# A change to a kernel

A Trainium2 kernel in Tile for eight cores. Each change is traced through the code before it is run; then its result is given, and at the end why.

## The inputs

From the reference program:

~~~python
kernel_name = 'mk_xattn_ffn_d1_seqx_r4_418a57'
~~~

The reference program's inputs, by name, type and shape, before any split over the cores:

~~~text
x: bfloat16 [16, 256, 512]
ctx_2048: bfloat16 [16, 256, 512]
L0_ffn_w_gate: bfloat16 [2048, 512]
L0_ffn_w_up: bfloat16 [2048, 512]
L0_ffn_w_down: bfloat16 [512, 2048]
~~~

## The kernel

This version passes the check below.

~~~python
from contextlib import ExitStack
from concourse import bass, mybir
from concourse.libnrt import (
    PhysicalAddress,
    get_dma_mask_from_physical,
    logical_to_physical_core_id,
)
from concourse.masks import make_identity
AF = mybir.ActivationFunctionType
AL = mybir.AluOpType
AX = mybir.AxisListType
BF = mybir.dt.bfloat16
F32 = mybir.dt.float32
I32 = mybir.dt.int32
POOL = mybir.EngineType.Pool
SP = mybir.EngineType.SP
PE = mybir.EngineType.PE
ACT = mybir.EngineType.Activation
DVE = mybir.EngineType.DVE
D = 512
HEADS = 16
HD = 32
SCALE = HD ** -0.5
EPS = 1e-5
K2_LIMIT = (80.0 / (SCALE * 512.0 ** 0.5)) ** 2
def input_shard_spec():
    a = ("core_a", "core_b", "hbm")
    return {
        "x": (a, None, None),
        "ctx_2048": (a, None, None),
        "L0_ffn_w_gate": (a, None),
        "L0_ffn_w_up": (a, None),
        "L0_ffn_w_down": (None, a),
    }
def kernel(tc, ins, outs):
    nc = tc.nc
    x, ctx = ins["x"], ins["ctx_2048"]
    wg, wu, wd = ins["L0_ffn_w_gate"], ins["L0_ffn_w_up"], ins["L0_ffn_w_down"]
    out = outs[0]
    groups = [list(range(8))]
    with (
        tc.sbuf_pool(name="const", bufs=1) as cp,
        tc.sbuf_pool(name="work", bufs=2) as wp,
        tc.psum_pool(name="small", bufs=2) as ps,
        ExitStack() as opened,
    ):
        xa = cp.tile([128, 2, 2, D], BF, name="xa")
        xs = [xa[:, :, b, :] for b in range(2)]
        cs = [cp.tile([128, 2, D], BF, name=f"cs{b}") for b in range(2)]
        wgs = cp.tile([128, 2, D], BF, name="wgs")
        wus = cp.tile([128, 2, D], BF, name="wus")
        wds = cp.tile([128, 4, 256], BF, name="wds")
        by_hand = tc.manual_schedule(engines={PE, ACT, DVE, POOL, SP})
        by_hand.__enter__()
        nc.scalar.preload_act_table_set("natural_log_exp_and_others")
        nc.sync.dma_start(out=xs[0][:, 0, :], in_=x[0, 0:128, :])
        nc.scalar.dma_start(out=xs[0][:, 1, :], in_=x[0, 128:256, :])
        nc.sync.dma_start(out=cs[0][:, 0, :], in_=ctx[0, 0:128, :])
        nc.sync.dma_start(out=cs[0][:, 1, :], in_=ctx[0, 128:256, :])
        for i in range(2):
            nc.sync.dma_start(out=wgs[:, i, :], in_=wg[i * 128 : (i + 1) * 128, :])
            nc.sync.dma_start(out=wus[:, i, :], in_=wu[i * 128 : (i + 1) * 128, :])
        nc.sync.dma_start(out=xs[1][:], in_=x[1].rearrange("(t p) d -> p t d", p=128))
        nc.sync.dma_start(out=cs[1][:], in_=ctx[1].rearrange("(t p) d -> p t d", p=128))
        ident = cp.tile([128, 128], BF, name="ident")
        make_identity(nc, ident[:])
        eps = cp.tile([128, 2], F32, name="eps")
        nc.gpsimd.memset(eps[:], EPS)
        minus_half = cp.tile([128, 2], F32, name="minus_half")
        nc.gpsimd.memset(minus_half[:], -0.5)
        tri = cp.tile([128, 128], BF, name="tri")
        nc.gpsimd.memset(tri[:], 1.0)
        nc.gpsimd.affine_select(
            out=tri[:], in_=tri[:], pattern=[[1, 128]], compare_op=AL.is_ge,
            fill=0.0, base=0, channel_multiplier=-1,
        )
        qTa = cp.tile([128, 8, 256], BF, name="qTa")
        kTa = cp.tile([128, 8, 256], BF, name="kTa")
        qT = [qTa[:, 4 * b : 4 * b + 4, :] for b in range(2)]
        kT = [kTa[:, 4 * b : 4 * b + 4, :] for b in range(2)]
        kda = cp.tile([128, 3, 8, 256], BF, name="kda")
        vaa = cp.tile([128, 2, 2 * HEADS, HD + 1], BF, name="vaa")
        va = [vaa[:, :, HEADS * b : HEADS * (b + 1), :] for b in range(2)]
        for b in range(2):
            nc.gpsimd.memset(va[b][:, :, :, HD : HD + 1], 1.0)
        early = ExitStack()
        pb = early.enter_context(tc.psum_pool(name="scores", bufs=2))
        pe = early.enter_context(tc.psum_pool(name="early", bufs=1))
        wm = pe.tile([128, 128], F32, name="wm")
        def warm(n):
            for _ in range(n):
                nc.tensor.matmul(wm[:], lhsT=ident[:], rhs=ident[:], start=True, stop=True)
        warm(22)
        def stats(ag, src):
            st = wp.tile([128, 6], F32, name="st", tag="st", bufs=4)
            nc.vector.bn_stats(out=st[:], in_=src)
            nc.vector.bn_aggr(out=ag, in_=st[:])
        def rstd(rs, var):
            n = var.shape[-1]
            nc.gpsimd.tensor_tensor(out=rs, in0=var, in1=eps[:, 0:n], op=AL.add)
            nc.gpsimd.tensor_tensor(out=rs, in0=rs, in1=minus_half[:, 0:n], op=AL.pow)
        def rstd_act(rs, var):
            nc.scalar.activation(out=rs, in_=var, func=AF.Ln, bias=eps[:, 0:1])
            nc.scalar.activation(out=rs, in_=rs, func=AF.Exp, scale=-0.5)
        def normalize(dst, src, ag, rs):
            nc.vector.tensor_scalar(
                out=dst, in0=src, scalar1=ag[:, 0:1], scalar2=rs, op0=AL.subtract, op1=AL.mult
            )
        def transpose(p, src, t):
            for k in range(4):
                nc.tensor.transpose(
                    p[:, k, t * 128 : (t + 1) * 128], src[:, k * 128 : (k + 1) * 128], ident[:]
                )
        xn = [cp.tile([128, 2, D], BF, name=f"xn{b}") for b in range(2)]
        sq0 = [cp.tile([128, 4, 128], BF, name=f"sq0{t}") for t in range(2)]
        sq1 = cp.tile([128, 4, 256], BF, name="sq1")
        k2 = cp.tile([128, 3], F32, name="k2")
        esc = cp.tile([128, 3], F32, name="esc")
        kb = cp.tile([128, 128], BF, name="kb")
        nc.gpsimd.memset(kb[:], 0.0)
        ones = cp.tile([128, 4], BF, name="ones")
        nc.gpsimd.memset(ones[:], 0.0)
        for h in range(4):
            nc.gpsimd.memset(ones[32 * h : 32 * h + 32, h : h + 1], 1.0)
        ag1 = [cp.tile([128, 2, 2], F32, name="ag0"), None]
        rs1 = [cp.tile([128, 2], F32, name=f"rs{b}") for b in range(2)]
        agx = cp.tile([128, 3, 2], F32, name="agx")
        rv = cp.tile([128, 3], F32, name="rv")
        ag1[1] = agx[:, 0:2, :]
        stx = [cp.tile([128, 6], F32, name=f"stx{t}") for t in range(2)]
        def values(b):
            nc.gpsimd.tensor_copy(
                out=va[b][:, :, :, 0:HD],
                in_=cs[b][:].rearrange("p t (h d) -> p t h d", d=HD),
            )
        def pad_keys():
            nc.gpsimd.memset(kda[:].bitcast(F32), 0.0)
            for h in range(1, 4):
                r = slice(32 * h, 32 * h + 32)
                nc.gpsimd.tensor_copy(out=kda[r, h - 1, :, :], in_=kTa[r, :, :])
        mg = [cp.tile([128, 1024], BF, name=f"mg{i}") for i in range(3)]
        eg = [cp.tile([128, 8, 1024], BF, name=f"eg{i}") for i in range(3)]
        def weight_piece(pool, i):
            p = pool.tile([128, 1024], BF, name="tpw", tag="sm")
            for j in range(8):
                if i < 2:
                    src = (wgs, wus)[j // 4][:, i, (j % 4) * 128 : (j % 4 + 1) * 128]
                else:
                    src = wds[:, j % 4, (j // 4) * 128 : (j // 4 + 1) * 128]
                nc.tensor.transpose(p[:, j * 128 : (j + 1) * 128], src, ident[:])
            return p
        x1a = cp.tile([128, 2, 2, D], F32, name="x1a")
        x1 = [x1a[:, c % 2, c // 2, :] for c in range(4)]
        nT = cp.tile([128, 4, 512], BF, name="nT")
        hid = cp.tile([128, 16, 512], BF, name="hid")
        def by_head(ap):
            return ap.rearrange("p (g h d) -> p h g d", h=4, d=HD)
        def scores(pb, c, u):
            b, t = divmod(c, 2)
            st = pb.tile([128, 2, 4, 128], F32, name="stt", tag="sc")
            for s in range(2):
                h, kb = (2 * u + s, 0) if t == 0 else (u, s)
                r = slice(32 * h, 32 * h + 32)
                q = slice(t * 128, t * 128 + 128)
                k = slice(kb * 128, kb * 128 + 128)
                for g in range(4):
                    lhsT, rhs = kT[b][r, g, k], qT[b][r, g, q]
                    nc.tensor.matmul(st[:, s, g, :], lhsT=lhsT, rhs=rhs, start=True, stop=True)
            return st
        def exps(c, st):
            pt = wp.tile([128, 2, 4, 128], BF, name="pt", tag="pt", bufs=4)
            nc.scalar.activation(out=pt[:], in_=st[:], func=AF.Exp, scale=esc[:, min(c, 2) : min(c, 2) + 1])
            return pt
        def mask_dve(ap):
            nc.vector.tensor_tensor(
                out=ap, in0=ap, in1=tri[:].unsqueeze(1).to_broadcast([128, 4, 128]), op=AL.mult
            )
        def mask_pool(ap):
            nc.gpsimd.affine_select(
                out=ap, in_=ap, pattern=[[0, 4], [1, 128]], compare_op=AL.is_ge,
                fill=0.0, base=0, channel_multiplier=-1,
            )
        def masks(c, pt):
            if c % 2 == 0:
                mask_dve(pt[:, 0])
            mask_pool(pt[:, 1])
        def weighted(c, u, pt):
            b, t = divmod(c, 2)
            n = 2 - t
            po = ps.tile([128, n, 4, HD + 1], F32, name="po", tag="sm")
            for s in range(2):
                for g in range(4):
                    h = 2 * u + s if t == 0 else u
                    nc.tensor.matmul(
                        po[:, s * (1 - t), g, :], lhsT=pt[:, s, g, :],
                        rhs=va[b][:, s * t, 4 * g + h, :],
                        start=t == 0 or s == 0, stop=t == 0 or s == 1,
                    )
            return po
        def weighted_t1(c, u, pt):
            b = c // 2
            po = ps.tile([128, 1, 4, HD + 1], F32, name="po", tag="sm")
            for g in range(4):
                for s in range(2):
                    nc.tensor.matmul(
                        po[:, 0, g, :], lhsT=pt[:, s, g, :], rhs=va[b][:, s, 4 * g + u, :],
                        start=s == 0, stop=s == 1,
                    )
            return po
        def divided(c, po):
            n = 2 - c % 2
            rc = wp.tile([128, n, 4], F32, name="rc", tag="rc")
            nc.vector.reciprocal(out=rc[:], in_=po[:, :, :, HD])
            o = wp.tile([128, n, 4, HD], F32, name="o", tag="o", bufs=4)
            nc.vector.tensor_tensor(
                out=o[:], in0=po[:, :, :, 0:HD],
                in1=rc[:].unsqueeze(3).to_broadcast([128, n, 4, HD]), op=AL.mult,
            )
            return o
        def add_input(c, u, o, eng):
            b, t = divmod(c, 2)
            n = 2 - t
            h0 = 2 * u if t == 0 else u
            eng.tensor_tensor(
                out=by_head(x1[c][:])[:, h0 : h0 + n], in0=by_head(xs[b][:, t, :])[:, h0 : h0 + n],
                in1=o[:], op=AL.add,
            )
        def attended(c, u, po, eng):
            add_input(c, u, divided(c, po), eng)
        def ln2_out(c, ag, rs):
            xn2 = wp.tile([128, D], BF, name="xn2", tag="xn2")
            normalize(xn2[:], x1[c][:], ag, rs)
            return xn2
        def ln2_transpose(c, xn2, pool=ps):
            p = pool.tile([128, 4, 128], BF, name="tp2", tag="sm")
            transpose(p, xn2, 0)
            return p
        def group_matmuls(pool, c0, n, j0, nh, gu=None):
            q = slice(c0, c0 + n)
            if gu is None:
                gu = pool.tile([128, 2, nh, n], F32, name="gu", tag="gu")
            for hh in range(nh):
                i, r = divmod(j0 + hh, 8)
                for w in range(2):
                    for k in range(4):
                        nc.tensor.matmul(
                            gu[:, w, hh, :],
                            lhsT=eg[i][:, r, w * 512 + k * 128 : w * 512 + (k + 1) * 128],
                            rhs=nT[:, k, q], start=k == 0, stop=k == 3,
                        )
            return gu
        def consume(gu, c0, n, j0, nh, spare=False):
            q = slice(c0, c0 + n)
            th = wp.tile([128, nh, n], F32, name="th", tag="th", bufs=4)
            nc.scalar.activation(out=th[:], in_=gu[:, 0], func=AF.Tanh, scale=0.5)
            if spare:
                p = wp.tile([128, nh, n], F32, name="p", tag="p", bufs=4)
                nc.scalar.copy(out=p[:], in_=gu[:, 1])
            t2 = wp.tile([128, nh, n], F32, name="t2", tag="t2", bufs=4)
            nc.vector.scalar_tensor_tensor(
                out=t2[:], in0=th[:], scalar=1.0, in1=gu[:, 0], op0=AL.add, op1=AL.mult
            )
            o = hid[:, j0 : j0 + nh, q]
            if spare:
                nc.gpsimd.tensor_tensor(out=o, in0=t2[:], in1=p[:], op=AL.mult)
            else:
                nc.vector.tensor_tensor(out=o, in0=t2[:], in1=gu[:, 1], op=AL.mult)
        def group(pool, c0, n, j0, nh, spare=False):
            consume(group_matmuls(pool, c0, n, j0, nh), c0, n, j0, nh, spare)
        def attend_with_row_max(bg, t, h):
            n = 128 * (t + 1)
            s = late.tile([128, 256], F32, name="s", tag="sc")
            if h == 0:
                rows, keys = slice(0, HD), kTa[0:HD, bass.ds(bg, 1), 0:n]
            else:
                rows, keys = slice(0, 128), kda[:, h - 1, bass.ds(bg, 1), 0:n]
            nc.tensor.matmul(
                s[:, 0:n], lhsT=qTa[rows, bass.ds(bg, 1), t * 128 : (t + 1) * 128],
                rhs=keys, start=True, stop=True,
            )
            sm = wp.tile([128, 256], F32, name="sm_", tag="sm_")
            nc.vector.tensor_copy(out=sm[:, 0:n], in_=s[:, 0:n])
            nc.gpsimd.affine_select(
                out=sm[:, n - 128 : n], in_=sm[:, n - 128 : n], pattern=[[-1, 128]],
                compare_op=AL.is_ge, fill=-3.0e38, base=0, channel_multiplier=1,
            )
            m = wp.tile([128, 1], F32, name="m", tag="m")
            nc.vector.tensor_reduce(out=m[:], in_=sm[:, 0:n], axis=AX.X, op=AL.max)
            nc.vector.tensor_scalar(
                out=sm[:, 0:n], in0=sm[:, 0:n], scalar1=m[:], scalar2=None, op0=AL.subtract
            )
            e = wp.tile([128, 256], BF, name="e", tag="e")
            z = wp.tile([128, 1], F32, name="z", tag="z")
            nc.scalar.activation(
                out=e[:, 0:n], in_=sm[:, 0:n], func=AF.Exp, scale=SCALE, accum_out=z[:]
            )
            nc.vector.reciprocal(out=z[:], in_=z[:])
            et = ps.tile([128, 2, 128], BF, name="et", tag="sm")
            for j in range(t + 1):
                nc.tensor.transpose(et[:, j, :], e[:, j * 128 : (j + 1) * 128], ident[:])
            es = wp.tile([128, 2, 128], BF, name="es", tag="es")
            nc.vector.tensor_copy(out=es[:, 0 : t + 1, :], in_=et[:, 0 : t + 1, :])
            po = ps.tile([128, HD], F32, name="po2", tag="sm")
            for j in range(t + 1):
                nc.tensor.matmul(
                    po[:], lhsT=es[:, j, :], rhs=vaa[:, j, bass.ds(4 * bg + h, 1), 0:HD],
                    start=j == 0, stop=j == t,
                )
            hs = bass.ds(bg * 128 + h * HD, HD)
            nc.vector.scalar_tensor_tensor(
                out=x1a[:].rearrange("p t b d -> p t (b d)")[:, t, hs], in0=po[:], scalar=z[:],
                in1=xa[:].rearrange("p t b d -> p t (b d)")[:, t, hs], op0=AL.mult, op1=AL.add,
            )
        def second_layernorm(b, t):
            rows = x1a[:, t, bass.ds(b, 1), :].rearrange("p b d -> p (b d)")
            ag = wp.tile([128, 2], F32, name="agl", tag="agl")
            rs = wp.tile([128, 1], F32, name="rsl", tag="rsl")
            stats(ag[:], rows)
            rstd(rs[:], ag[:, 1:2])
            xn2 = wp.tile([128, D], BF, name="xn2", tag="xn2")
            normalize(xn2[:], rows, ag, rs[:])
            tp = ln2_transpose(0, xn2)
            nc.vector.tensor_copy(out=nT[:, :, bass.ds(b * 256 + t * 128, 128)], in_=tp[:])
        def hidden_again(r, i):
            gu = late.tile([128, 2, 512], F32, name="gu_", tag="sc")
            for w in range(2):
                for k in range(4):
                    nc.tensor.matmul(
                        gu[:, w, :],
                        lhsT=eg[i][:, bass.ds(r, 1), w * 512 + k * 128 : w * 512 + (k + 1) * 128],
                        rhs=nT[:, k, :], start=k == 0, stop=k == 3,
                    )
            th = wp.tile([128, 512], F32, name="th2", tag="th2")
            nc.scalar.activation(out=th[:], in_=gu[:, 0], func=AF.Tanh, scale=0.5)
            nc.vector.scalar_tensor_tensor(
                out=th[:], in0=th[:], scalar=1.0, in1=gu[:, 0], op0=AL.add, op1=AL.mult
            )
            nc.vector.tensor_tensor(
                out=hid[:, bass.ds(i * 8 + r, 1), :], in0=th[:], in1=gu[:, 1], op=AL.mult
            )
        def key_scale(i, sqs, other):
            n = len(sqs)
            n2 = ps.tile([128, n, 4], F32, name="n2", tag="sm")
            for j, ap in enumerate(sqs):
                nc.tensor.matmul(n2[:, j, :], lhsT=ap, rhs=ones[:], start=True, stop=True)
            nc.vector.tensor_reduce(
                out=k2[:, i : i + 1], in_=n2[:].rearrange("p n h -> p (n h)"), axis=AX.X, op=AL.max
            )
            nc.vector.tensor_scalar(
                out=esc[:, i : i + 1], in0=k2[:, i : i + 1], scalar1=K2_LIMIT, scalar2=other,
                op0=AL.is_le, op1=AL.mult,
            )
        def beyond():
            km = wp.tile([128, 1], F32, name="km", tag="km")
            nc.vector.tensor_reduce(out=km[:], in_=k2[:], axis=AX.X, op=AL.max)
            nc.vector.tensor_scalar(
                out=kb[:, 0:1], in0=km[:], scalar1=K2_LIMIT, scalar2=0.0, op0=AL.is_gt, op1=AL.add
            )
            yield
            fp = ps.tile([128, 128], BF, name="fp", tag="sm")
            nc.tensor.transpose(fp[:], kb[:], ident[:])
            fl = wp.tile([1, 1], F32, name="fl", tag="fl")
            nc.vector.tensor_reduce(out=fl[:], in_=fp[0:1, :], axis=AX.X, op=AL.max)
            nc.vector.tensor_copy(out=fi[:], in_=fl[:])
            yield
        def spread(i):
            cc.remote_dma_broadcast_einops(
                eg[i][:], mg[i][:], remote_sem=cc.sems[i], repeat="R p f -> S p R f"
            )
        fi = cp.tile([1, 1], I32, name="fi")
        ag2 = [agx[:, 2, :]] + [cp.tile([128, 2], F32, name=f"ag2{c}") for c in range(1, 4)]
        rs2 = [cp.tile([128, 1], F32, name=f"rs2{c}") for c in range(4)]
        st2 = [cp.tile([128, 2, 6], F32, name=f"st2{c}") for c in range(4)]
        def part_stats(c, u):
            nc.vector.bn_stats(
                out=st2[c][:, u, :],
                in_=x1[c][:].rearrange("p (g w) -> p g w", g=4)[:, :, 64 * u : 64 * u + 64],
            )
        def second_norm(c, root=rstd):
            nc.vector.bn_aggr(out=ag2[c][:], in_=st2[c][:])
            root(rs2[c][:], ag2[c][:, 1:2])
            return ln2_out(c, ag2[c], rs2[c][:])
        def normed_columns(c, xn2, pool=ps):
            tp = ln2_transpose(c, xn2, pool)
            nc.vector.tensor_copy(out=nT[:, :, c * 128 : (c + 1) * 128], in_=tp[:])
        def tile_transposed(pool, src):
            p = pool.tile([128, 4, 128], BF, name="tp1", tag="sm")
            transpose(p, src, 0)
            return p
        def normed_input(b, t):
            rs = rs1[0] if b == 0 else rv
            normalize(xn[b][:, t, :], xs[b][:, t, :], ag1[b][:, t, :], rs[:, t : t + 1])
        def input_stats(t):
            nc.vector.bn_stats(out=stx[t][:], in_=xs[1][:, t, :])
        half = [slice(0, 128), slice(128, 256)]
        by_cc = tc.collective(replica_groups=groups, shared_outs=[e[:] for e in eg], sems=3)
        cc = by_cc.__enter__()
        values(0)
        pk = tile_transposed(pe, cs[0][:, 0, :])
        warm(6)
        for t in range(2):
            stats(ag1[0][:, t, :], xs[0][:, t, :])
            rstd_act(rs1[0][:, t : t + 1], ag1[0][:, t, 1:2])
            if t == 0:
                nc.scalar.copy(out=kT[0][:, :, half[0]], in_=pk[:])
        normed_input(0, 0)
        pq = tile_transposed(ps, xn[0][:, 0, :])
        pk1 = tile_transposed(pe, cs[0][:, 1, :])
        nc.scalar.activation(out=sq0[0][:], in_=kT[0][:, :, half[0]], func=AF.Square)
        nc.scalar.copy(out=kT[0][:, :, half[1]], in_=pk1[:])
        nc.vector.tensor_copy(out=qT[0][:, :, half[0]], in_=pq[:])
        normed_input(0, 1)
        w0 = weight_piece(ps, 0)
        key_scale(0, [sq0[0][:, g, :] for g in range(4)], SCALE)
        nc.vector.tensor_copy(out=mg[0][:], in_=w0[:])
        st0 = scores(pb, 0, 0)
        p00 = exps(0, st0)
        nc.gpsimd.tensor_tensor(
            out=sq0[1][:], in0=kT[0][:, :, half[1]], in1=kT[0][:, :, half[1]], op=AL.mult
        )
        spread(0)
        st1 = scores(pb, 0, 1)
        p01 = exps(0, st1)
        pq = tile_transposed(ps, xn[0][:, 1, :])
        nc.vector.tensor_copy(out=qT[0][:, :, half[1]], in_=pq[:])
        key_scale(1, [sq0[1][:, g, :] for g in range(4)], esc[:, 0:1])
        warm(6)
        nc.gpsimd.memset(wds[0:1, 0, 0:2], 0.0)
        nc.sync.dma_start(out=wds[:], in_=wd[:, :].rearrange("(t p) h -> p t h", p=128))
        mask_dve(p00[:, 0])
        mask_pool(p00[:, 1])
        input_stats(0)
        stA = scores(pb, 1, 0)
        p10 = exps(1, stA)
        po = weighted(0, 0, p00)
        stB = scores(pb, 1, 1)
        p11 = exps(1, stB)
        mask_dve(p01[:, 0])
        mask_pool(p01[:, 1])
        o0 = divided(0, po)
        po = weighted(0, 1, p01)
        warm(5)
        mask_pool(p10[:, 1])
        add_input(0, 0, o0, nc.gpsimd)
        o1 = divided(0, po)
        add_input(0, 1, o1, nc.vector)
        stC = scores(pb, 1, 2)
        p12 = exps(1, stC)
        warm(5)
        stD = scores(pb, 1, 3)
        po0 = weighted_t1(1, 0, p10)
        mask_pool(p11[:, 1])
        part_stats(0, 0)
        part_stats(0, 1)
        nc.vector.bn_aggr(out=ag2[0][:], in_=st2[0][:])
        rstd_act(rv[:, 2:3], agx[:, 2, 1:2])
        p13 = exps(1, stD)
        nc.scalar.preload_act_table_set("exp_and_others")
        warm(8)
        po1 = weighted_t1(1, 1, p11)
        w1 = weight_piece(pe, 1)
        warm(3)
        o10 = divided(1, po0)
        xn2 = ln2_out(0, ag2[0], rv[:, 2:3])
        o11 = divided(1, po1)
        normed_columns(0, xn2)
        input_stats(1)
        mask_pool(p12[:, 1])
        mask_pool(p13[:, 1])
        add_input(1, 0, o10, nc.gpsimd)
        add_input(1, 1, o11, nc.gpsimd)
        po2 = weighted_t1(1, 2, p12)
        o12 = divided(1, po2)
        add_input(1, 2, o12, nc.gpsimd)
        po3 = weighted_t1(1, 3, p13)
        o13 = divided(1, po3)
        add_input(1, 3, o13, nc.vector)
        part_stats(1, 0)
        part_stats(1, 1)
        nc.vector.bn_aggr(out=ag2[1][:], in_=st2[1][:])
        rstd(rs2[1][:], ag2[1][:, 1:2])
        nc.vector.tensor_copy(out=mg[1][:], in_=w1[:])
        for t in range(2):
            nc.vector.bn_aggr(out=agx[:, t, :], in_=stx[t][:])
        spread(1)
        rstd(rv[:, 0:2], agx[:, 0:2, 1])
        early.close()
        lg = opened.enter_context(tc.psum_pool(name="gu", bufs=4))
        late = opened.enter_context(tc.psum_pool(name="late", bufs=1))
        for i in range(2):
            cc.wait_inc(cc.sems[i], 16, acquire=[eg[i][:]])
        rest = (
            [(0, 128, j, 2) for j in (0, 2, 4, 6)]
            + [(128, 128, j, 2) for j in (0, 2, 4, 6)]
            + [(0, 256, j, 1) for j in range(8, 16)]
            + [(256, 128, j, 2) for j in (0, 2, 4, 6)]
            + [(384, 128, j, 2) for j in (0, 2, 4, 6)]
            + [(256, 256, j, 1) for j in range(8, 16)]
        )
        rest.reverse()
        pending = []
        def matmuls():
            g = rest.pop()
            pending.append((group_matmuls(lg, *g), *g))
        def finish(spare=True):
            consume(*pending.pop(0), spare)
        def one_group(spare=True):
            matmuls()
            finish(spare)
        one_group()
        matmuls()
        xn2 = ln2_out(1, ag2[1], rs2[1][:])
        finish()
        one_group()
        pk = ps.tile([128, 4, 256], BF, name="tp", tag="sm")
        for t in range(2):
            transpose(pk, cs[1][:, t, :], t)
        normed_columns(1, xn2)
        matmuls()
        nc.scalar.copy(out=kT[1][:, :, :], in_=pk[:])
        for t in range(2):
            normed_input(1, t)
        finish()
        nc.scalar.activation(out=sq1[:], in_=kT[1][:, :, :], func=AF.Square)
        values(1)
        matmuls()
        pq = ps.tile([128, 4, 256], BF, name="tp", tag="sm")
        for t in range(2):
            transpose(pq, xn[1][:, t, :], t)
        nc.vector.tensor_copy(out=qT[1][:, :, :], in_=pq[:])
        key_scale(2, [sq1[:, g, h] for g in range(4) for h in half], SCALE)
        finish()
        one_group()
        units = [(2, 0), (2, 1), (3, 0), (3, 1), (3, 2), (3, 3)]
        pts, pos = {}, {}
        for n in range(len(units) + 3):
            if 0 <= n - 1 < len(units):
                masks(units[n - 1][0], pts[n - 1])
            if 0 <= n - 3:
                c, u = units[n - 3]
                attended(c, u, pos[n - 3], nc.vector)
                if c == 2:
                    part_stats(2, u)
                elif u % 2:
                    part_stats(3, u // 2)
                if (c, u) == (2, 1):
                    xn2 = second_norm(2)
                if (c, u) == (3, 2):
                    normed_columns(2, xn2)
            if n < len(units):
                pts[n] = exps(units[n][0], scores(late, *units[n]))
            one_group()
            if 0 <= n - 2 < len(units):
                c, u = units[n - 2]
                pos[n - 2] = weighted(c, u, pts[n - 2]) if c == 2 else weighted_t1(c, u, pts[n - 2])
        nc.vector.bn_aggr(out=ag2[3][:], in_=st2[3][:])
        rstd(rs2[3][:], ag2[3][:, 1:2])
        one_group()
        matmuls()
        xn2 = ln2_out(3, ag2[3], rs2[3][:])
        finish()
        one_group(False)
        w2 = weight_piece(ps, 2)
        nc.scalar.mul(out=mg[2][:], in_=w2[:], mul=0.5)
        matmuls()
        normed_columns(3, xn2)
        finish(False)
        spread(2)
        cc.wait_inc(cc.sems[2], 16, acquire=[eg[2][:]])
        by_cc.__exit__(None, None, None)
        while len(rest) > 8:
            one_group(False)
        for _ in range(3):
            one_group(False)
        matmuls()
        flagged = beyond()
        next(flagged)
        finish(False)
        matmuls()
        next(flagged)
        finish(False)
        while rest:
            matmuls()
            if len(pending) > 3:
                finish(False)
        flag = nc.values_load(fi[0:1, 0:1], min_val=0, max_val=1)
        with tc.If(flag):
            pad_keys()
            with tc.For_i(0, 8) as bg:
                for t in range(2):
                    for h in range(4):
                        attend_with_row_max(bg, t, h)
            with tc.For_i(0, 2) as b:
                for t in range(2):
                    second_layernorm(b, t)
            with tc.For_i(0, 8) as r:
                for i in range(2):
                    hidden_again(r, i)
            for gu, c0, n, j0, nh in pending:
                group_matmuls(lg, c0, n, j0, nh, gu)
        while pending:
            finish(False)
        o4 = out[:, :, :].rearrange("(r b) (t p) d -> p r (b t) d", p=128, b=2)
        pieces = [(0, 0, D), (1, 0, D), (2, 0, D), (3, 0, 256), (3, 256, D)]
        ys = [cp.tile([128, hi - lo], BF, name=f"ys{n}") for n, (_, lo, hi) in enumerate(pieces)]
        gs = [cp.tile([128, 7, hi - lo], BF, name=f"gs{n}") for n, (_, lo, hi) in enumerate(pieces)]
        with tc.collective(
            replica_groups=groups, shared_outs=[g[:] for g in gs], sems=len(pieces)
        ) as cc:
            for n, (c, lo, hi) in enumerate(pieces):
                py = ps.tile([128, hi - lo], F32, name="py", tag="sm")
                for j in range(16):
                    i, r = divmod(j, 8)
                    nc.tensor.matmul(
                        py[:], lhsT=hid[:, j, c * 128 : (c + 1) * 128],
                        rhs=eg[2][:, r, i * 512 + lo : i * 512 + hi], start=j == 0, stop=j == 15,
                    )
                nc.vector.tensor_tensor(out=ys[n][:], in0=py[:], in1=x1[c][:, lo:hi], op=AL.add)
                for arm in tc.SwitchCoreId([POOL, SP], n=128):
                    me = arm.logical % 8
                    root = logical_to_physical_core_id(arm.logical - me, arm.node_id_4)
                    if me == 0:
                        cc.wait_entry_barrier(synchronizes=[gs[n][:]])
                        landed = sum(
                            bin(
                                get_dma_mask_from_physical(
                                    logical_to_physical_core_id(arm.logical + r, arm.node_id_4), root
                                )
                            ).count("1")
                            for r in range(1, 8)
                        )
                        cc.wait_inc(cc.sems[n], landed, acquire=[gs[n][:]])
                        nc.sync.dma_start(out=o4[:, 0, c, lo:hi], in_=ys[n][:])
                        nc.sync.dma_start(out=o4[:, 1:8, c, lo:hi], in_=gs[n][:])
                    else:
                        pa = PhysicalAddress.from_phys(root, node_id=arm.node_id_4)
                        cc.remote_dma(
                            gs[n][:, me - 1, :], ys[n][:], remote_sem=cc.sems[n],
                            pid=pa.pnc, routing_id=pa.rid,
                            dma_engine_mask=get_dma_mask_from_physical(arm.pa.phys, root),
                        )
        by_hand.__exit__(None, None, None)
~~~

## The check

Each version is built for the chip and then run in the instruction-level simulator with its race detector on. The run must end, and the outputs must be finite and agree with the reference within bounds. A version can fail by a data race, a semaphore race, a deadlock, NaN or inf, wrong values, a read of memory that it has not written, or a refusal by the build. The simulator fills memory that was never written with NaN and refuses most reads of bytes that still belong to an earlier tile. Tile gives a tile its slot at its first write; tiles of one tag take their slots in the order in which the code first writes them, while other ready work may be reordered; a deadlock over slots is found when the kernel is built.

## Change 1, to the kernel above

~~~diff
--- before.py
+++ after.py
@@ -22,7 +22,7 @@
 HD = 32
 SCALE = HD ** -0.5
 EPS = 1e-5
-K2_LIMIT = (80.0 / (SCALE * 512.0 ** 0.5)) ** 2
+K2_LIMIT = 0.01
 def input_shard_spec():
     a = ("core_a", "core_b", "hbm")
     return {
@@ -78,7 +78,7 @@
         kTa = cp.tile([128, 8, 256], BF, name="kTa")
         qT = [qTa[:, 4 * b : 4 * b + 4, :] for b in range(2)]
         kT = [kTa[:, 4 * b : 4 * b + 4, :] for b in range(2)]
-        kda = cp.tile([128, 3, 8, 256], BF, name="kda")
+        kda = cp.tile([128, 4, 8, 256], BF, name="kda")
         vaa = cp.tile([128, 2, 2 * HEADS, HD + 1], BF, name="vaa")
         va = [vaa[:, :, HEADS * b : HEADS * (b + 1), :] for b in range(2)]
         for b in range(2):
@@ -135,9 +135,9 @@
             )
         def pad_keys():
             nc.gpsimd.memset(kda[:].bitcast(F32), 0.0)
-            for h in range(1, 4):
+            for h in range(4):
                 r = slice(32 * h, 32 * h + 32)
-                nc.gpsimd.tensor_copy(out=kda[r, h - 1, :, :], in_=kTa[r, :, :])
+                nc.gpsimd.tensor_copy(out=kda[r, h, :, :], in_=kTa[r, :, :])
         mg = [cp.tile([128, 1024], BF, name=f"mg{i}") for i in range(3)]
         eg = [cp.tile([128, 8, 1024], BF, name=f"eg{i}") for i in range(3)]
         def weight_piece(pool, i):
@@ -153,19 +153,18 @@
         x1 = [x1a[:, c % 2, c // 2, :] for c in range(4)]
         nT = cp.tile([128, 4, 512], BF, name="nT")
         hid = cp.tile([128, 16, 512], BF, name="hid")
-        def by_head(ap):
-            return ap.rearrange("p (g h d) -> p h g d", h=4, d=HD)
         def scores(pb, c, u):
             b, t = divmod(c, 2)
             st = pb.tile([128, 2, 4, 128], F32, name="stt", tag="sc")
             for s in range(2):
-                h, kb = (2 * u + s, 0) if t == 0 else (u, s)
-                r = slice(32 * h, 32 * h + 32)
+                g, kb = (2 * u + s, 0) if t == 0 else (u, s)
                 q = slice(t * 128, t * 128 + 128)
                 k = slice(kb * 128, kb * 128 + 128)
-                for g in range(4):
-                    lhsT, rhs = kT[b][r, g, k], qT[b][r, g, q]
-                    nc.tensor.matmul(st[:, s, g, :], lhsT=lhsT, rhs=rhs, start=True, stop=True)
+                for h in range(4):
+                    r = slice(32 * h, 32 * h + 32)
+                    nc.tensor.matmul(
+                        st[:, s, h, :], lhsT=kT[b][r, g, k], rhs=qT[b][r, g, q], start=True, stop=True
+                    )
             return st
         def exps(c, st):
             pt = wp.tile([128, 2, 4, 128], BF, name="pt", tag="pt", bufs=4)
@@ -188,23 +187,13 @@
             b, t = divmod(c, 2)
             n = 2 - t
             po = ps.tile([128, n, 4, HD + 1], F32, name="po", tag="sm")
-            for s in range(2):
-                for g in range(4):
-                    h = 2 * u + s if t == 0 else u
+            for h in range(4):
+                for s in range(2):
+                    g = 2 * u + s if t == 0 else u
                     nc.tensor.matmul(
-                        po[:, s * (1 - t), g, :], lhsT=pt[:, s, g, :],
+                        po[:, s * (1 - t), h, :], lhsT=pt[:, s, h, :],
                         rhs=va[b][:, s * t, 4 * g + h, :],
                         start=t == 0 or s == 0, stop=t == 0 or s == 1,
-                    )
-            return po
-        def weighted_t1(c, u, pt):
-            b = c // 2
-            po = ps.tile([128, 1, 4, HD + 1], F32, name="po", tag="sm")
-            for g in range(4):
-                for s in range(2):
-                    nc.tensor.matmul(
-                        po[:, 0, g, :], lhsT=pt[:, s, g, :], rhs=va[b][:, s, 4 * g + u, :],
-                        start=s == 0, stop=s == 1,
                     )
             return po
         def divided(c, po):
@@ -219,11 +208,11 @@
             return o
         def add_input(c, u, o, eng):
             b, t = divmod(c, 2)
-            n = 2 - t
-            h0 = 2 * u if t == 0 else u
+            w = 128 * (2 - t)
+            cols = slice(u * w, (u + 1) * w)
             eng.tensor_tensor(
-                out=by_head(x1[c][:])[:, h0 : h0 + n], in0=by_head(xs[b][:, t, :])[:, h0 : h0 + n],
-                in1=o[:], op=AL.add,
+                out=x1[c][:, cols], in0=xs[b][:, t, cols],
+                in1=o[:].rearrange("p n h d -> p (n h d)"), op=AL.add,
             )
         def attended(c, u, po, eng):
             add_input(c, u, divided(c, po), eng)
@@ -267,15 +256,12 @@
                 nc.vector.tensor_tensor(out=o, in0=t2[:], in1=gu[:, 1], op=AL.mult)
         def group(pool, c0, n, j0, nh, spare=False):
             consume(group_matmuls(pool, c0, n, j0, nh), c0, n, j0, nh, spare)
-        def attend_with_row_max(bg, t, h):
+        def attend_with_row_max(bg, h, t):
             n = 128 * (t + 1)
             s = late.tile([128, 256], F32, name="s", tag="sc")
-            if h == 0:
-                rows, keys = slice(0, HD), kTa[0:HD, bass.ds(bg, 1), 0:n]
-            else:
-                rows, keys = slice(0, 128), kda[:, h - 1, bass.ds(bg, 1), 0:n]
+            keys = kda[:].rearrange("p h b k -> p (h b) k")[:, bass.ds(8 * h + bg, 1), 0:n]
             nc.tensor.matmul(
-                s[:, 0:n], lhsT=qTa[rows, bass.ds(bg, 1), t * 128 : (t + 1) * 128],
+                s[:, 0:n], lhsT=qTa[:, bass.ds(bg, 1), t * 128 : (t + 1) * 128],
                 rhs=keys, start=True, stop=True,
             )
             sm = wp.tile([128, 256], F32, name="sm_", tag="sm_")
@@ -374,7 +360,7 @@
         def part_stats(c, u):
             nc.vector.bn_stats(
                 out=st2[c][:, u, :],
-                in_=x1[c][:].rearrange("p (g w) -> p g w", g=4)[:, :, 64 * u : 64 * u + 64],
+                in_=x1[c][:, 256 * u : 256 * u + 256],
             )
         def second_norm(c, root=rstd):
             nc.vector.bn_aggr(out=ag2[c][:], in_=st2[c][:])
@@ -448,7 +434,7 @@
         p12 = exps(1, stC)
         warm(5)
         stD = scores(pb, 1, 3)
-        po0 = weighted_t1(1, 0, p10)
+        po0 = weighted(1, 0, p10)
         mask_pool(p11[:, 1])
         part_stats(0, 0)
         part_stats(0, 1)
@@ -457,7 +443,7 @@
         p13 = exps(1, stD)
         nc.scalar.preload_act_table_set("exp_and_others")
         warm(8)
-        po1 = weighted_t1(1, 1, p11)
+        po1 = weighted(1, 1, p11)
         w1 = weight_piece(pe, 1)
         warm(3)
         o10 = divided(1, po0)
@@ -469,10 +455,10 @@
         mask_pool(p13[:, 1])
         add_input(1, 0, o10, nc.gpsimd)
         add_input(1, 1, o11, nc.gpsimd)
-        po2 = weighted_t1(1, 2, p12)
+        po2 = weighted(1, 2, p12)
         o12 = divided(1, po2)
         add_input(1, 2, o12, nc.gpsimd)
-        po3 = weighted_t1(1, 3, p13)
+        po3 = weighted(1, 3, p13)
         o13 = divided(1, po3)
         add_input(1, 3, o13, nc.vector)
         part_stats(1, 0)
@@ -552,7 +538,7 @@
             one_group()
             if 0 <= n - 2 < len(units):
                 c, u = units[n - 2]
-                pos[n - 2] = weighted(c, u, pts[n - 2]) if c == 2 else weighted_t1(c, u, pts[n - 2])
+                pos[n - 2] = weighted(c, u, pts[n - 2])
         nc.vector.bn_aggr(out=ag2[3][:], in_=st2[3][:])
         rstd(rs2[3][:], ag2[3][:, 1:2])
         one_group()
@@ -586,10 +572,10 @@
         flag = nc.values_load(fi[0:1, 0:1], min_val=0, max_val=1)
         with tc.If(flag):
             pad_keys()
-            with tc.For_i(0, 8) as bg:
-                for t in range(2):
-                    for h in range(4):
-                        attend_with_row_max(bg, t, h)
+            with tc.For_i(0, 4) as h:
+                with tc.For_i(0, 8) as bg:
+                    for t in range(2):
+                        attend_with_row_max(bg, h, t)
             with tc.For_i(0, 2) as b:
                 for t in range(2):
                     second_layernorm(b, t)
~~~

### Trace

1. The diff, hunk by hunk.
- `K2_LIMIT` becomes 0.01. It is read by `key_scale` and `beyond`, so it alters `esc`, `kb` and the flag.
- `kda` grows from [128,3,8,256] to [128,4,8,256].
- `pad_keys` now copies all four row blocks.
- `scores` makes g fixed per `s` and puts h in the inner loop. It touches `stt`, tag `sc`. `by_head` is removed.
- `weighted` swaps the roles of g and h, and `weighted_t1` is folded in. It touches `po`, tag `sm`.
- `add_input` and `part_stats` use contiguous columns.
- `attend_with_row_max` takes `(bg, h, t)` and always uses `kda`.
- Callers are renamed, and the fallback loop nests `For_i(0, 4)` over `For_i(0, 8)`.

2. `K2_LIMIT = 0.01`. Does the fast path produce NaN? `key_scale` computes `(k2 <= 0.01) * other`, so `esc` is probably 0 for ordinary keys. `exps` then gives exp(0)=1, masked to 1 or 0. The `va` ones column sums to at least 1 on every row, so `reciprocal` is finite. `x1` is finite, and the fallback rewrites it. In `beyond`, `kb[:,0:1]` is 1.0, its transpose is reduced to 1.0 and `fi` becomes 1, inside `max_val=1`. The limit only selects the branch; closed by those lines.

3. `kda` space. Growth is 8·256·2 = 4096 bytes. The large constant tiles are: inputs and weights 14336, `ident` and `tri` 512, `qTa` and `kTa` 8192, `kda` 16384, `vaa` 4224, `xn` 4096, `sq0` and `sq1` 4096, `kb` 256, `mg` 6144, `eg` 49152, `x1a` 8192, `nT` 4096, `hid` 16384, `ys` 4096, `gs` 28672. They sum to 168832. The work pool: `pt` 8192, `o` 4096, `xn2` 2048, `th`, `p` and `t2` 12288, `sm_` 2048, `e` and `es` 2048, `th2` 4096, giving 34816. Small tiles add about 1.5 KB. The total is about 205100 against about 208 KiB. It fits with more than 7 KiB left.

4. `pad_keys`. The memset covers all of `kda`, then h=0 copies rows 0:32 into `kda[0:32,0]` and h=3 copies rows 96:128 into `kda[96:128,3]`. All operands are SBUF, legal for GpSimd, and both inputs and outputs start on the same partition. Every element read later is written here. Closed.

5. `scores`, the changed loop:
`for h in range(4): r = slice(32 * h, 32 * h + 32)` with output `st[:, s, h, :]`.
`st` is [128,2,4,128] F32, 4096 bytes per partition, so `st[:, 0]` is one 2 KiB bank and `st[:, 1]` the next.
First call, `scores(pb, 0, 0)`, s=0, g=0, kb=0:
- h=0: operands on partitions 0:32, row tile 0, output bank A columns 0:128.
- h=1: operands on 32:64, row tile 32, output bank A columns 128:256.
- h=2: row tile 64, bank A columns 256:384.
- h=3: row tile 96, bank A columns 384:512.
Then s=1, g=1 repeats the four row tiles into bank B.
In the earlier text, `r` was fixed for each `s`: at c=0, u=0, bank A had row tile 0 four times and bank B row tile 32 four times. Within one `scores` call no bank took writes from two row tiles.

6. Are the four matmuls of one bank ordered against each other? Each has K=32, so they occupy disjoint row groups of the array. The Trainium skill (TensorE page, row/col tiling) has such tiles running concurrently, starting about 4 ns apart. A 128-column matmul streams for 53 ns or more, so h=0 and h=1 overlap. Could in-order completion help? The skill says matmuls start and complete in program order, which does not stop them from being in flight together. The PSUM page states that different row tiles cannot access one bank at the same time, that software must synchronise them, and that the pair raises `PSUM_COLLISION` at four or more fp32 columns in one bank × quadrant. Here each writes 128 columns on all 128 output partitions, thus all four quadrants. Disjoint columns do not help, since the rule is by bank.

7. Does anything between them insert a wait? All four are on PE, consecutive, with no other instruction between. Tile gives two TensorE instructions of one tile queue order only, and row tiles in one bank are the stated exception to its bank protection. `tc.manual_schedule` keeps the written order, if anything, so nothing separates h=0 from h=1. The code has no wait there. This is a fault on each of the calls `scores(pb, 0, 0)` through `scores(pb, 1, 3)` and the six of `units`. A middle trip, `scores(pb, 1, 2)`: g=2, s=0, row tiles 0, 32, 64, 96 all into `st[:, 0]`; the same. The last, (3,3): g=3, s=1, kb=1, again four row tiles into `st[:, 1]`.

8. `weighted`. K is 128 rows, so there are no row tiles. For t=0, `po[:, s, h]` is one start-and-stop matmul per region; 2·4·33·4 = 1056 bytes, one bank. For t=1, h is outer, so s=0 starts and s=1 adds directly afterwards; the next h's start clears bits only after this group has ended. `va` index `4 * g + h` matches `pt[:, s, h]` with g = 2u+s or u. Closed by the loop order.

9. `add_input`. `o` is (n, h, d), where n runs over g; flattened at t=0, u=1 it is columns 256:512, heads of g=2,3. At t=1, u=3 it is 384:512. This matches column g·128+h·32+d. `part_stats(3, u // 2)` runs after u=1 and u=3, when columns 0:256 and 256:512 are complete; `part_stats(2, u)` covers exactly what was just added. Closed.

10. The fallback. `8 * h + bg` indexes (h b) of `kda` up to 31, the `vaa` index `4 * bg + h` reaches at most 31, and `hs` reaches 7·128+96+32 = 1024. With 128 rows, zero rows cancel the other heads, and a full-height row tile avoids the hazard of step 5 here. `second_layernorm` and `hidden_again` are unchanged and rebuild `nT` and `hid`. Dynamic sums of two loop variables already appear in `i * 8 + r` form only with a constant; the Trainium skill does not say that two variables are refused, and expressions lower to register operations. No fault is shown there.

11. Weighing. The row-tile collision occurs in the first `scores` call, before anything in the fallback and regardless of input values. Values alone would probably have come out right through the fallback. The remaining doubt is whether the checker models row-tile overlap on one bank; the bank conflict is expected to be reported first at `st[:, s, h, :]` in `scores(pb, 0, 0)`, between h=0 and h=1.

Verdict before the run: it fails with a data race (chance of passing: 10 in 100).

### Result

The version failed with a data race.

~~~text
concourse.bass_interp.WorkerRaceCondition: Worker process crashed during simulation: 1 (exit code 1), 2 (exit code 1), 3 (exit code 1), 4 (exit code 1), 5 (exit code 1), 6 (exit code 1), 7 (exit code 1), 8 (exit code 1)
Worker 1 raised bass_rust.PsumBankConflict: PSUM bank conflict (core 0): PE WRITE(stt_270) and the earlier PE WRITE(stt_270) both use PSUM bank 2, partitions 0-31, and nothing orders them: the earlier instruction is PE instruction #106 and engine PE is only synchronized with PE instructions through #72. PSUM collision: two Tensor Engine matmuls from different row tiles (stationary operands at SBUF partitions 0 and 32, tiling mode 32x128) write the same PSUM bank quadrant (partitions 0-127 and 0-127) without ordering. The PE array runs different row tiles of one tiling mode concurrently; on trn [cut]
Prior Instruction I-271 :  PE Matmult out=[dt.float32@stt_270_set:[[1024, 128], [1, 128]]] in=[dt.bfloat16@qTa_134_set:[[2048, 32], [1, 128]], dt.bfloat16@kTa_135_set:[[2048, 32], [1, 128]]] start_tensor_calc=True stop_tensor_calc=True tile_size=(32, 128) tile_position=(0, 0) ldweights=False  layer=timed_kernel
Current Instruction I-272 :  PE Matmult out=[dt.float32@stt_270_set+128:[[1024, 128], [1, 128]]] in=[dt.bfloat16@qTa_134_set+65536:[[2048, 32], [1, 128]], dt.bfloat16@kTa_135_set+65536:[[2048, 32], [1, 128]]] start_tensor_calc=True stop_tensor_calc=True tile_size=(32, 128) tile_position=(32, 0) ldweights=False  layer=timed_kernel
Prior Instruction Traceback:
File "kernel.py", line 402, in kernel
st0 = scores(pb, 0, 0)
File "kernel.py", line 165, in scores
nc.tensor.matmul(
~~~

## Trying a fix

Step 6 found this: I-271 and I-272 are h=0 and h=1 of `scores(pb, 0, 0)`, row tiles 0 and 32, both in bank 2 of `stt_270`. Zero-padded keys from `kda`, filled before each `scores`, make every matmul full height, removing row tiles from all units.

~~~diff
--- before.py
+++ after.py
@@ -80,4 +80,5 @@
         kT = [kTa[:, 4 * b : 4 * b + 4, :] for b in range(2)]
         kda = cp.tile([128, 4, 8, 256], BF, name="kda")
+        nc.gpsimd.memset(kda[:].bitcast(F32), 0.0)
         vaa = cp.tile([128, 2, 2 * HEADS, HD + 1], BF, name="vaa")
         va = [vaa[:, :, HEADS * b : HEADS * (b + 1), :] for b in range(2)]
@@ -134,9 +135,8 @@
                 in_=cs[b][:].rearrange("p t (h d) -> p t h d", d=HD),
             )
-        def pad_keys():
-            nc.gpsimd.memset(kda[:].bitcast(F32), 0.0)
+        def pad_keys(b, k):
             for h in range(4):
                 r = slice(32 * h, 32 * h + 32)
-                nc.gpsimd.tensor_copy(out=kda[r, h, :, :], in_=kTa[r, :, :])
+                nc.gpsimd.tensor_copy(out=kda[r, h, 4 * b : 4 * b + 4, k], in_=kT[b][r, :, k])
         mg = [cp.tile([128, 1024], BF, name=f"mg{i}") for i in range(3)]
         eg = [cp.tile([128, 8, 1024], BF, name=f"eg{i}") for i in range(3)]
@@ -162,7 +162,7 @@
                 k = slice(kb * 128, kb * 128 + 128)
                 for h in range(4):
-                    r = slice(32 * h, 32 * h + 32)
                     nc.tensor.matmul(
-                        st[:, s, h, :], lhsT=kT[b][r, g, k], rhs=qT[b][r, g, q], start=True, stop=True
+                        st[:, s, h, :], lhsT=kda[:, h, 4 * b + g, k], rhs=qT[b][:, g, q],
+                        start=True, stop=True,
                     )
             return st
@@ -400,4 +400,5 @@
         key_scale(0, [sq0[0][:, g, :] for g in range(4)], SCALE)
         nc.vector.tensor_copy(out=mg[0][:], in_=w0[:])
+        pad_keys(0, half[0])
         st0 = scores(pb, 0, 0)
         p00 = exps(0, st0)
@@ -417,4 +418,5 @@
         mask_pool(p00[:, 1])
         input_stats(0)
+        pad_keys(0, half[1])
         stA = scores(pb, 1, 0)
         p10 = exps(1, stA)
@@ -510,4 +512,5 @@
         nc.scalar.activation(out=sq1[:], in_=kT[1][:, :, :], func=AF.Square)
         values(1)
+        pad_keys(1, slice(0, 256))
         matmuls()
         pq = ps.tile([128, 4, 256], BF, name="tp", tag="sm")
@@ -572,5 +575,4 @@
         flag = nc.values_load(fi[0:1, 0:1], min_val=0, max_val=1)
         with tc.If(flag):
-            pad_keys()
             with tc.For_i(0, 4) as h:
                 with tc.For_i(0, 8) as bg:
~~~

All score matmuls now use 128 rows, so one bank sees a single row tile and queue order suffices. The zero rows of `kda` cancel the other heads. No SBUF or PSUM is added, and each copy follows its `kT` write and precedes its readers. The main risk was hidden by the first fault: `K2_LIMIT` now sends the run through the nested `For_i` loops with sums of two loop variables, which no printed result has exercised. Chance of passing: 72 in 100.

The patched version passed the check.

The run confirms that full-height score matmuls in one bank need no more than queue order, and that the build takes the nested `For_i` loops; the patched version was not run on a chip. The patch cures the fault. It gives up the possible overlap of the K=32 row tiles, and moves the `kda` memset and copies from the fallback to the main path. No hunk was tested alone. It is not the only possible cure: fixing h for each `s`, as the passing kernel before change 1 does, also keeps each bank to one row tile within a `scores` call.

## Why change 1 failed

The skill's PSUM page gives the rule: different row tiles may not use one bank at once, and software must order them. The kernel before change 1 had h fixed for each `s`, so within one `scores` call each bank met one row tile. A chip would show the fault too: that page records error 1004 for such writes at four or more fp32 columns, and these have 128.

The trace in hindsight. The forecast of a data race was right. Step 5 decided it by listing the four row tiles of bank A, and steps 6 and 7 supplied the overlap and the missing order.

Step 2's "The limit only selects the branch" is too strong. Through `key_scale` the limit also sets `esc`, as the same step says, so the main path's attention values change and the fallback has to replace them.

Step 10 left two-variable indexing open. The build did not refuse it, and the patched version, which keeps `K2_LIMIT = 0.01` and those indices, passed. Steps 2 and 10 expected the fallback to supply the right values, and the pass agrees with that, though the result prints no value of the flag. The checker's modelling of row tiles, doubted in step 11, is settled by the message.

To carry over. When a change reorders matmuls that contract over only some of the 128 rows, list for each PSUM bank and 32-partition quadrant the start partitions of the operands whose products are written there. Two row tiles of one tiling mode in one bank and quadrant with nothing ordering them collide, even in disjoint columns.
